# A change to a kernel

A Trainium2 kernel in raw Bass. Each change is traced through the code before it is run; then its result is given, and at the end why.

## The inputs

From the reference program:

~~~python
kernel_name = 'mk_sandwich_d1_jaxref_r8_9cdc19'
_drawn_inputs = setup_inputs
def setup_inputs(seed: int=0):
    np.random.seed(seed)
    _w = jnp.asarray
    def _L0_attn_setup():
        import jax, jax.numpy as jnp
        import numpy as np
        EPS = 1e-08
        def rms_norm(x, scale):
            d = x.shape[-1]
            norm = jnp.linalg.norm(x, ord=2, axis=-1, keepdims=True)
            rms = norm * d ** (-0.5)
            return scale * (x / (rms + EPS))
        key = jax.random.key(seed)
        ks = jax.random.split(key, 4)
        B, N, C, H = (2, 256, 128, 16)
        hd = C // H
        x = jax.random.normal(ks[0], (B, N, C), dtype=jnp.float32)
        Wqkv = jax.random.normal(ks[1], (C, 3 * C), dtype=jnp.float32) * C ** (-0.5)
        Wproj = jax.random.normal(ks[2], (C, C), dtype=jnp.float32) * C ** (-0.5)
        bproj = jnp.zeros((C,), dtype=jnp.float32)
        q_scale = jnp.ones((hd,), dtype=jnp.float32)
        k_scale = jnp.ones((hd,), dtype=jnp.float32)
        return {'x': x, 'Wqkv': Wqkv, 'Wproj': Wproj, 'bproj': bproj, 'q_scale': q_scale, 'k_scale': k_scale}
    _L0_attn_in = _L0_attn_setup()
    def _L0_ffn_setup():
        import jax, jax.numpy as jnp
        import numpy as np
        E, K = (8, 2)
        DM, DE = (128, 352)
        B, S = (1, 256)
        EPS = 1e-06
        def _rmsnorm(x, w):
            var = jnp.mean(jnp.square(x), axis=-1, keepdims=True)
            return x * jax.lax.rsqrt(var + EPS) * w
        key = jax.random.key(seed)
        kx, kg, k1, k2, k3 = jax.random.split(key, 5)
        def kaiming_uniform(k, shape, fan_in):
            bound = 1.0 / np.sqrt(fan_in)
            return jax.random.uniform(k, shape, jnp.float32, -bound, bound)
        return {'x': jax.random.normal(kx, (B, S, DM), jnp.float32), 'gate_w': kaiming_uniform(kg, (E, DM), DM), 'rms_w': jnp.ones((DM,), jnp.float32), 'W1': kaiming_uniform(k1, (E, DE, DM), DE * DM), 'W2': kaiming_uniform(k2, (E, DE, DM), DE * DM), 'W3': kaiming_uniform(k3, (E, DM, DE), DM * DE)}
    _L0_ffn_in = _L0_ffn_setup()
    _d = {'L0_attn_x': _L0_attn_in['x'], 'L0_attn_Wqkv': _L0_attn_in['Wqkv'], 'L0_attn_Wproj': _L0_attn_in['Wproj'], 'L0_attn_bproj': _L0_attn_in['bproj'], 'L0_attn_q_scale': _L0_attn_in['q_scale'], 'L0_attn_k_scale': _L0_attn_in['k_scale'], 'L0_ffn_gate_w': _L0_ffn_in['gate_w'], 'L0_ffn_rms_w': _L0_ffn_in['rms_w'], 'L0_ffn_W1': _L0_ffn_in['W1'], 'L0_ffn_W2': _L0_ffn_in['W2'], 'L0_ffn_W3': _L0_ffn_in['W3']}
    _x0 = _d['L0_attn_x']
    _d['L0_attn_x'] = jax.random.normal(jax.random.fold_in(jax.random.key(seed), 1), (4, 512, 128), dtype=_x0.dtype)
    del _x0
    return _d
def setup_inputs(seed=0):
    import zlib
    import numpy as np
    out = dict(_drawn_inputs(seed))
    spreads = {'L0_attn_bproj': (0.0, 0.1),
     'L0_attn_q_scale': (1.0, 0.2),
     'L0_attn_k_scale': (1.0, 0.2),
     'L0_ffn_rms_w': (1.0, 0.6)}
    factors = {'L0_ffn_gate_w': 47.621, 'L0_ffn_W1': 44.297, 'L0_ffn_W2': 43.579, 'L0_ffn_W3': 43.438}
    for name, (base, spread) in spreads.items():
        noise = np.random.default_rng([zlib.crc32(name.encode()), seed]).standard_normal(out[name].shape)
        drawn = base * np.exp(spread * noise) if base else spread * noise
        out[name] = jnp.asarray(drawn.astype(out[name].dtype))
    for name, factor in factors.items():
        out[name] = (out[name] * factor).astype(out[name].dtype)
    return out
~~~

## The kernel

This version passes the check below. Parts that the changes do not touch are left out, as marked.

~~~python
import concourse.bass as bass
from concourse import mybir
from contextlib import ExitStack
F32 = mybir.dt.float32
F16 = mybir.dt.float16
U32 = mybir.dt.uint32
ALU = mybir.AluOpType
ACT = mybir.ActivationFunctionType
AX = mybir.AxisListType
P = 128
B, N, C = 4, 512, 128
T = N // P
H, HD = 16, 8
G = H // 4
E, DE = 8, 352
PARTS = [(0, 128), (128, 128), (256, 96)]
TILES = E * len(PARTS)
UNITS = G * T
# ... lines 19 to 37 stand in the diff
        return self.base + self.names.index(name)
class Steps:
    def __init__(self, eng, sem, b, per):
        self.eng, self.sem, self.b, self.per, self.n = eng, sem, b, per, 0
    def do(self, instruction):
        self.n += 1
        assert self.n <= self.per
        instruction.then_inc(self.sem, 1)
    def wait(self):
        self.eng.wait_ge(self.sem, self.b * self.per + self.n)
def layers(nc, x, wqkv, wproj, bproj, q_scale, k_scale, gate_wT, rms_w, w1T, w2T, w3T, out):
    with ExitStack() as ctx:
        def sb(name, shape, dt=F32):
            return ctx.enter_context(nc.sbuf_tensor(name, shape, dt))
        def sem(name):
            return ctx.enter_context(nc.semaphore(name))
        stream = sb("stream", [P, B * T, C])
        wqkv_sb = sb("wqkv_sb", [P, 3 * C])
# ... lines 56 to 60 left out
        qks = sb("qks", [P, H * HD])
        w_raw = sb("w_raw", [P, 2, E * DE])
        w_hi = sb("w_hi", [P, 2, E * DE], F16)
        w_lo = sb("w_lo", [P, 2, E * DE], F16)
        w3 = sb("w3", [P, E, 3, C])
        gw = sb("gw", [P, E])
        gw_hi = sb("gw_hi", [P, E], F16)
        gw_lo = sb("gw_lo", [P, E], F16)
        ident = sb("ident", [P, P])
        ident16 = sb("ident16", [P, P], F16)
        expert_no = sb("expert_no", [P, E])
        half = sb("half", [P, T * 2 * H])
        neg_half = sb("neg_half", [P, T])
        qks_neg = sb("qks_neg", [P, H * HD])
        qks_max = sb("qks_max", [P, 1])
# ... lines 76 to 81 stand in the diff
        var_eps = sb("var_eps", [P, T])
        rstd = sb("rstd", [P, T])
        xn = sb("xn", [P, T, C])
        xnT = sb("xnT", [P, N])
        qkv = sb("qkv", [P, T, 3 * C])
        squares = sb("squares", [P, T, 2 * C])
# ... lines 88 to 92 left out
        qn = sb("qn", [P, T * H, HD])
        kn = sb("kn", [P, T, H * HD])
        kw = sb("kw", [P, T * H, HD])
        stack = sb("stack", [P, 2, T * H, 2, 2, HD], F16)
        qkT = sb("qkT", [P, 2 * G, N], F16)
        v_ext = sb("v_ext", [P, T * H, 32])
        PR = 8
        probs = sb("probs", [P, PR, N])
        oT = sb("oT", [P, N])
        recip = sb("recip", [P, T, 4])
        attn = sb("attn", [P, T, C])
        attnT = sb("attnT", [P, N])
        z = sb("z", [P, T, C])
        zn = sb("zn", [P, T, C])
        p_stats = sb("p_stats", [P, T, 6])
        p_moments = sb("p_moments", [P, T, 2])
        p_var = sb("p_var", [P, T])
# ... lines 110 to 116 stand in the diff
        logit = sb("logit", [P, T, E])
        top = sb("top", [P, T, E])
        top_at = sb("top_at", [P, T, E], U32)
        top_no = sb("top_no", [P, T, 2])
        gap = sb("gap", [P, T])
        e2 = sb("e2", [P, T])
        e_sum = sb("e_sum", [P, T])
        e_inv = sb("e_inv", [P, T])
        w_top = sb("w_top", [P, 2, T])
        w_a = sb("w_a", [P, T, E])
        w_b = sb("w_b", [P, T, E])
        route = sb("route", [P, B, T * E])
        route_now = sb("route_now", [P, T * E])
        th = sb("th", [P, 2, N])
        act2 = sb("act2", [P, 2, N])
        HR = 3
        hid = sb("hid", [P, HR, N])
        acc = sb("acc", [P, T, C])
        f_stats = sb("f_stats", [P, T, 6])
        f_moments = sb("f_moments", [P, T, 2])
        f_var = sb("f_var", [P, T])
        f_rstd = sb("f_rstd", [P, T])
# ... lines 139 to 148 stand in the diff
            sem(n) for n in ("ident_zero", "ident", "ident16", "constants", "v_zero"))
        s_c = sem("constant_steps")
        s_split = sem("weights_split")
        s_full, s_free = sem("misc_full"), sem("misc_free")
# ... lines 153 to 163 stand in the diff
        s_route_now = sem("route_now")
# ... lines 165 to 170 stand in the diff
            return ap[:, bass.ds(b * T + t, 1), :].rearrange("p a c -> p (a c)")
        def batch_of(ap, b):
            if isinstance(b, int):
                return ap[:, b, :]
            return ap[:, bass.ds(b, 1), :].rearrange("p a n -> p (a n)")
        def some(b):
            return not isinstance(b, int) or b > 0
        def iterations(eng, run):
            run(None, None, 0)
            run(0, None, 1)
            with eng.Fori(1, B - 1) as b:
                run(b, b - 1, b + 1)
            run(B - 1, B - 2, None)
            run(None, B - 1, None)
        @block.sync
# ... lines 186 to 192 stand in the diff
            sp.dma_start(wproj_sb[:, :], wproj).then_inc(s_attn_w, 16)
            sp.dma_start(bproj_sb[:, :], bproj).then_inc(s_attn_w, 16)
            sp.dma_start(rms_sb[:, :], rms_w).then_inc(s_attn_w, 16)
            sp.dma_start(gw[:, :], gate_wT).then_inc(s_ffn_w, 16)
            sp.dma_start(w_raw[:, 0, :], w1T).then_inc(s_ffn_w, 16)
            sp.dma_start(w_raw[:, 1, :], w2T).then_inc(s_ffn_w, 16)
            for i, (first, rows_i) in enumerate(PARTS):
                sp.dma_start(w3[0:rows_i, :, i, :],
                             w3T[:, first:first + rows_i, :].rearrange("e p m -> p e m")).then_inc(s_w3, 16)
            def store(b):
                sp.wait_ge(s_result, b + 1)
                dst = out[b] if isinstance(b, int) else out[bass.ds(b, 1)].rearrange("a n c -> (a n) c")
                sp.dma_start(dst.rearrange("(t p) c -> p t c", p=P), result[:, :, :]).then_inc(s_out, 16)
            def run(att, ffn, prep):
# ... lines 207 to 218 stand in the diff
            pool.iota(expert_no[:, :], [[1, E]], base=0, channel_multiplier=0,
                      allow_small_or_imprecise_dtypes=True).then_inc(s_const, 1)
            pool.memset(v_ext[:, :, :], 0.0).then_inc(s_vzero, 1)
# ... lines 222 to 228 stand in the diff
            def run(att, ffn, prep):
                if prep is not None:
                    norm_power(prep, s_var, s_rstd, var_eps, rstd, 0, 1)
                    pool.wait_ge(s_msq, prep + 1)
                    pool.tensor_tensor(rms[:, :], msq[:, :], half[:, :], ALU.pow).then_inc(s_rms, 1)
                    if some(prep):
                        pool.wait_ge(s_pv, prep * UNITS)
                    pool.wait_ge(s_free, Uses(att, True)["qkv3"] + 1)
                    pool.tensor_tensor(held_pool[:, :], half[:, 0:1], half[:, 0:1], ALU.mult)
                    for t in range(T):
                        ins = pool.tensor_copy(v_ext[:, t * H:(t + 1) * H, 0:HD],
# ... lines 240 to 257 stand in the diff
                for t in range(T):
# ... lines 259 to 264 stand in the diff
                    ins = transposes(misc, lambda t: xn[:, t, :], ident)
                elif name.startswith("qkv"):
                    t = int(name[3:])
                    fill(uses, name)
                    ins = pe.matmul(misc[:, 0:3 * C], xnT[:, t * P:(t + 1) * P], wqkv_sb[:, :],
                                    start=True, stop=True)
                elif name.startswith("stack"):
                    t = int(name[5:])
                    pe.wait_ge(s_stack, prep + 1)
                    fill(uses, name)
                    for qk in range(2):
                        for g in range(G):
                            at = (qk * G + g) * P
                            src = stack[:, qk, t * H + 4 * g:t * H + 4 * g + 4, :, :, :]
                            ins = pe.transpose(misc16[:, at:at + P],
                                               src.rearrange("p h a b c -> p (h a b c)"), ident16[:, :])
                elif name.startswith("oT"):
                    g = int(name[2:])
                    pe.wait_ge(s_o, att * G + g + 1)
                    fill(uses, name)
                    ins = transposes(misc, lambda t: oT[:, t * P:(t + 1) * P], ident)
                elif name == "aT":
                    fill(uses, name)
                    pe.wait_ge(s_free, uses["oT3"] + 1)
                    ins = transposes(misc, lambda t: attn[:, t, :], ident)
                elif name == "proj":
                    fill(uses, name)
                    pe.wait_ge(s_free, uses["aT"] + 1)
                    for t in range(T):
                        ins = pe.matmul(misc[:, t * C:(t + 1) * C], attnT[:, t * P:(t + 1) * P],
                                        wproj_sb[:, :], start=True, stop=True)
                elif name == "yT":
                    pe.wait_ge(s_y, att + 1)
                    fill(uses, name)
                    for s in range(2):
                        for t in range(T):
                            at = s * N + t * P
                            ins = pe.transpose(misc16[:, at:at + P], y_split[:, s, t, :], ident16[:, :])
                elif name == "logits":
                    fill(uses, name)
                    now = batch_of(yT, att)
                    for t in range(T):
                        for i, (s, w) in enumerate(((0, gw_hi), (0, gw_lo), (1, gw_hi), (1, gw_lo))):
                            at = s * N + t * P
                            ins = pe.matmul(misc[:, t * E:(t + 1) * E], yT_static(at), w[:, :],
                                            start=i == 0, stop=i == 3)
# ... lines 311 to 326 stand in the diff
                pe.wait_ge(s_exp, b * 4 * UNITS + 4 * u + 4)
                if u == 0:
                    pe.wait_ge(s_v, b + 1)
                if m == 0 and (g > 0 or some(b)):
                    pe.wait_ge(s_o, b * G + g)
                for j in range(4):
                    ins = pe.matmul(o_bank[32 * j:32 * j + 32, :], v_ext[:, m * H + 4 * g + j, :],
# ... lines 334 to 357 stand in the diff
            def run(att, ffn, prep):
                nonlocal y_now
                if att is None and ffn is None:
                    uses = Uses(None, True)
                    for name in PREP_USES:
# ... lines 363 to 368 stand in the diff
                    y_now = batch_of(yT, att)
                if ffn is not None:
# ... lines 371 to 406 stand in the diff
                    if name == "qkv0" and some(prep):
                        act.wait_ge(s_v, prep)
                    t = int(name[3:])
                    copy_out(uses, name, qkv[:, t, :], misc[:, 0:3 * C])
                elif name.startswith("stack"):
                    t = int(name[5:])
                    copy_out(uses, name, qkT[:, :, t * P:(t + 1) * P],
                             misc16.rearrange("p (a n) -> p a n", n=P))
                elif name == "aT":
# ... lines 416 to 422 stand in the diff
                    if u >= 2:
# ... lines 424 to 452 stand in the diff
                                misc_use(name, uses, att, prep)
                        if s == SLOTS - 1:
                            act.wait_ge(s_gap, att + 1)
                            act.activation(e2[:, :], gap[:, :], ACT.Exp).then_inc(s_e2, 1)
            iterations(act, run)
# ... lines 458 to 463 stand in the diff
                                        op0=ALU.mult, op1=ALU.mult))
            c.wait()
            c.do(v.tensor_scalar(qks_neg[:, :], qks[:, :], -1.0, None, ALU.mult))
            c.wait()
            c.do(v.tensor_tensor(squares[:, 0, 0:P], qks[:, :], qks_neg[:, :], ALU.max))
            c.wait()
            c.do(v.reduce_max(qks_max[:, :], squares[:, 0, 0:P], AX.X))
            c.wait()
            c.do(v.tensor_scalar(shift0[:, :], qks_max[:, :], -float(HD), SAFE, ALU.mult, ALU.add))
            c.wait()
# ... lines 474 to 480 stand in the diff
                    c.do(v.tensor_copy(gw_hi[:, :], gw[:, :]))
                    c.wait()
                    c.do(v.tensor_tensor(gw_lo[:, :], gw[:, :], gw_hi[:, :], ALU.subtract))
# ... lines 484 to 486 left out
            def moments_of(st, src, s_mom, mom, var, ready):
                for t in range(T):
                    st.do(v.bn_stats(s_mom[:, t, :], src(t)))
                st.wait()
                st.do(v.tensor_copy(held_dve[:, :], half[:, 0:1]))
                for t in range(T):
                    st.do(v.bn_aggr(mom[:, t, :], s_mom[:, t, :]))
                st.wait()
                v.tensor_scalar(var[:, :], mom[:, :, 1], LN_EPS, None, ALU.add).then_inc(ready, 1)
# ... lines 496 to 499 left out
            def prep_ln(b):
                st = Steps(dve, s_prep, b, PREP_STEPS)
                dve.wait_ge(s_x if some(b) else s_x0, 16)
                moments_of(st, lambda t: tile_of(stream, b, t), stats, moments, var_eps, s_var)
                return st
            def prep_xn(b, st):
                dve.wait_ge(s_rstd, b + 1)
                for t in range(T):
                    ins = v.tensor_scalar(xn[:, t, :], tile_of(stream, b, t), moments[:, t, 0:1],
# ... lines 509 to 511 left out
                st.wait()
                ins.then_inc(s_xn, 1)
            def prep_squares(b, st, uses):
                dve.wait_ge(s_free, uses["qkv3"] + 1)
                st.do(v.tensor_tensor(squares[:, :, :], qkv[:, :, 0:2 * C], qkv[:, :, 0:2 * C], ALU.mult))
                st.wait()
                st.do(v.reduce_sum(ssq[:, :], squares[:, :, :].rearrange("p t (h c) -> p (t h) c", c=HD), AX.X))
                st.wait()
                v.tensor_scalar(msq[:, :], ssq[:, :], 1.0 / HD, None, ALU.mult).then_inc(s_msq, 1)
            def prep_norm(b, st):
                dve.wait_ge(s_rms, b + 1)
                st.do(v.tensor_scalar(rms_eps[:, :], rms[:, :], QK_EPS, None, ALU.add))
                st.wait()
                st.do(v.reciprocal(inv[:, :], rms_eps[:, :]))
                st.wait()
                by_head = inv[:, :].rearrange("p (t h a) -> p t h a", t=T, a=1)
                for dst, first, h0 in ((qn[:, :, :].rearrange("p (t h) c -> p t h c", t=T), 0, 0),
                                       (kn[:, :, :].rearrange("p t (h c) -> p t h c", c=HD), C, H)):
# ... lines 530 to 556 stand in the diff
                v.reciprocal(recip[:, :, :], view[:, :, :, HD]).then_inc(s_attn, 1)
                dve.wait_ge(s_attn, b * G + g + 1)
                v.tensor_tensor(attn[:, :, 32 * g:32 * g + 32].rearrange("p t (j c) -> p t j c", c=HD),
# ... lines 560 to 566 stand in the diff
                v.tensor_tensor(z[:, :, :], misc[:, :].rearrange("p (t c) -> p t c", t=T),
                                spread(bproj_sb[:, :].rearrange("p (a c) -> p a c", a=1), 1, T),
                                ALU.add).then_inc(s_free, 1)
                dve.wait_ge(s_free, uses["proj"] + 1)
                moments_of(st, lambda t: z[:, t, :], p_stats, p_moments, p_var, s_pvar)
                return st
            def post_x1(b, st):
                dve.wait_ge(s_prstd, 3 * b + 1)
                normalised(st, lambda t: zn[:, t, :], lambda t: z[:, t, :], p_moments, p_rstd)
                st.wait()
                for t in range(T):
                    st.do(v.tensor_tensor(x1[:, t, :], tile_of(stream, b, t), zn[:, t, :], ALU.add))
                st.wait()
                moments_of(st, lambda t: x1[:, t, :], p_stats, p_moments, p_var, s_pvar)
            def post_xin(b, st):
                dve.wait_ge(s_prstd, 3 * b + 2)
# ... lines 583 to 598 stand in the diff
                st.wait()
                v.tensor_tensor(y_split[:, 1, :, :], y[:, :, :], y_split[:, 0, :, :],
                                ALU.subtract).then_inc(s_y, 1)
            def post_top(b, st, uses):
                dve.wait_ge(s_full, uses["logits"] + 1)
                v.tensor_copy(logit[:, :, :], misc[:, 0:T * E].rearrange("p (t e) -> p t e", t=T)
                              ).then_inc(s_free, 1)
                dve.wait_ge(s_free, uses["logits"] + 1)
                st.do(v.tensor_copy(held_dve[:, :], half[:, 0:1]))
                for t in range(T):
                    st.do(v.max(top[:, t, :], logit[:, t, :]))
                st.wait()
                v.tensor_tensor(gap[:, :], top[:, :, 1], top[:, :, 0], ALU.subtract).then_inc(s_gap, 1)
                for t in range(T):
                    st.do(v.max_index(top_at[:, t, :], top[:, t, :], logit[:, t, :]))
                st.wait()
                st.do(v.tensor_copy(top_no[:, :, :], top_at[:, :, 0:2]))
            def post_route(b, st):
                dve.wait_ge(s_e2, b + 1)
                st.do(v.tensor_scalar(e_sum[:, :], e2[:, :], 1.0, None, ALU.add))
                st.wait()
                st.do(v.reciprocal(e_inv[:, :], e_sum[:, :]))
                st.wait()
                st.do(v.tensor_scalar(w_top[:, 0, :], e_inv[:, :], 0.5, None, ALU.mult))
                st.wait()
                st.do(v.tensor_tensor(w_top[:, 1, :], w_top[:, 0, :], e2[:, :], ALU.mult))
                st.wait()
                for n, dst in enumerate((w_a, w_b)):
                    for t in range(T):
                        st.do(v.tensor_scalar(dst[:, t, :], expert_no[:, :], top_no[:, t, n:n + 1],
                                              w_top[:, n, t:t + 1], ALU.is_equal, ALU.mult))
                st.wait()
                st.do(v.tensor_tensor(batch_of(route, b), w_a[:, :, :].rearrange("p t e -> p (t e)"),
# ... lines 632 to 676 stand in the diff
            def run(att, ffn, prep):
                if att is None and ffn is None:
                    st = prep_ln(prep)
# ... lines 680 to 726 stand in the diff
           L0_ffn_gate_w, L0_ffn_rms_w, L0_ffn_W1, L0_ffn_W2, L0_ffn_W3):
    import numpy as np
    import concourse.bacc as bacc
    from concourse.bass_utils import run_bass_kernel_spmd
    def rows(a, repeat=1):
        return np.ascontiguousarray(np.broadcast_to(np.tile(np.asarray(a), repeat), (P, a.shape[0] * repeat)))
    arrays = {
        "x": np.ascontiguousarray(L0_attn_x),
        "wqkv": np.ascontiguousarray(L0_attn_Wqkv),
        "wproj": np.ascontiguousarray(L0_attn_Wproj),
        "bproj": rows(L0_attn_bproj),
        "q_scale": rows(L0_attn_q_scale, H),
        "k_scale": rows(L0_attn_k_scale, H),
# ... lines 740 to 752 left out
~~~

## The check

Each version is built for the chip and then run in the instruction-level simulator with its race detector on. The run must end, and the outputs must be finite and agree with the reference within bounds. A version can fail by a data race, a semaphore race, a deadlock, NaN or inf, wrong values, a read of memory that it has not written, or a refusal by the build. The simulator fills memory that was never written with NaN and refuses most reads of bytes that still belong to an earlier tile. The race detector takes semaphore waits and drains, with what follows from them, as order. Queue order serves between TensorE's matmuls and transposes, except in the row-tile case below; on another engine it does not order a compute instruction's write after an earlier compute instruction's read, whatever the distance. It also counts as data races, when nothing orders them, two engines on one PSUM bank and 32-partition quadrant, reads included; two matmuls from different row tiles of one tiling mode into one bank and quadrant; and two Pool instructions in which different Q7 cores both read or both write the same 16 partitions, the cores being counted from each operand's start partition. A wait on an engine's compute instruction covers its earlier compute instructions. Most reads of SBUF or PSUM bytes last written under another tensor's name are refused, padding included.

## Change 1, to the kernel above

~~~diff
--- before.py
+++ after.py
@@ -19,19 +19,25 @@
 SLOTS = TILES
 SAFE = 80.0
 LN_EPS, QK_EPS, FFN_EPS = 1e-5, 1e-8, 1e-6
-MISC = {2: ["xT"], 3: ["qkv0"], 4: ["qkv1"], 5: ["oT0", "qkv2"], 6: ["qkv3"], 9: ["oT1"], 13: ["oT2"],
+MISC = {1: ["xT"], 2: ["qkv0"], 3: ["qkv1"], 4: ["qkv2"], 5: ["oT0", "qkv3"], 9: ["oT1"], 13: ["oT2"],
         16: ["stack0"], 17: ["oT3", "stack1"], 18: ["aT", "stack2"], 19: ["proj", "stack3"],
         22: ["yT"], 23: ["logits"]}
+PREP_LN, PREP_XN, PREP_SQUARES, PREP_NORM, PREP_LOW = 0, 1, 6, 12, 14
+POST_Z, POST_X1, POST_XIN, POST_Y, POST_TOP = 19, 20, 21, 22, 23
 PREP_USES = ["xT", "qkv0", "qkv1", "qkv2", "qkv3", "stack0", "stack1", "stack2", "stack3"]
 ALL_USES = [name for slot in sorted(MISC) for name in MISC[slot]]
 POST_USES = [name for name in ALL_USES if name not in PREP_USES]
 N_PREP, N_ALL = len(PREP_USES), len(ALL_USES)
+CREDIT = 3
+def upto(n):
+    return n + CREDIT
 def spread(ap, axis, n):
     shape = list(ap.shape)
     shape[axis] = n
     return ap.broadcast_to(shape)
 class Uses:
     def __init__(self, b, prep):
+        self.alone = b is None
         self.base = 0 if b is None else b * N_ALL + N_PREP
         self.names = PREP_USES if b is None else ALL_USES if prep else POST_USES
     def __getitem__(self, name):
@@ -76,6 +82,7 @@
         shift0 = sb("shift0", [P, 1])
         shift = sb("shift", [P, 1])
         held_dve = sb("held_dve", [P, 1])
+        warm = sb("warm", [P, 1])
         held_pool = sb("held_pool", [P, 1])
         stats = sb("stats", [P, T, 6])
         moments = sb("moments", [P, T, 2])
@@ -110,7 +117,9 @@
         p_rstd = sb("p_rstd", [P, T])
         x1 = sb("x1", [P, T, C])
         xin = sb("xin", [P, T, C])
-        xin_sq = sb("xin_sq", [P, T, C])
+        xin_ms = sb("xin_ms", [P, 3, T])
+        y_rstd = sb("y_rstd", [P, T])
+        ffn_eps = sb("ffn_eps", [P, T])
         y = sb("y", [P, T, C])
         y_split = sb("y_split", [P, 2, T, C], F16)
         yT = sb("yT", [P, B, 2 * N], F16)
@@ -139,10 +148,15 @@
         fn = sb("fn", [P, T, C])
         result = sb("result", [P, T, C])
         bank = [ctx.enter_context(nc.psum_tensor(f"bank{i}", [P, N], F32)) for i in range(8)]
-        SR = 3
-        score = bank[0:SR]
-        o_bank, up, gate, down, misc = bank[3:8]
-        misc16 = misc[:, :].bitcast(F16)
+        o_bank, misc = bank[2], bank[7]
+        def score_banks(ffn):
+            return bank[0:2] if ffn is not None else bank[0:2] + bank[3:5]
+        up_banks = bank[3:5]
+        def gate_banks(att):
+            return bank[5:6] if att is not None else [bank[5], bank[0]]
+        def down_banks(att):
+            return bank[6:7] if att is not None else [bank[6], bank[1]]
+        s_wqkv = sem("wqkv_in")
         s_x0, s_x, s_small, s_attn_w, s_ffn_w, s_w3 = (
             sem(n) for n in ("x0_in", "x_in", "small_in", "attn_w_in", "ffn_w_in", "w3_in"))
         s_id0, s_ident, s_ident16, s_const, s_vzero = (
@@ -153,11 +167,13 @@
         s_prep = sem("prep_steps")
         s_var, s_rstd = sem("prep_var"), sem("prep_rstd")
         s_xn, s_msq, s_rms = sem("xn_ready"), sem("msq_ready"), sem("rms_ready")
+        s_qkn, s_high = sem("qk_normed"), sem("high_parts")
         s_stack, s_v = sem("stack_ready"), sem("v_ready")
         s_qk, s_exp, s_pv, s_o, s_attn = (
             sem(n) for n in ("scores_done", "probs_done", "pv_done", "o_copied", "attn_steps"))
         s_post, s_pvar, s_prstd, s_y = (
             sem(n) for n in ("post_steps", "post_var", "post_rstd", "y_ready"))
+        s_ms = sem("mean_square_steps")
         s_gap, s_e2 = sem("gap_ready"), sem("e2_ready")
         s_up, s_gate, s_tanh, s_act, s_hid, s_dn, s_comb = (
             sem(n) for n in ("up_done", "gate_done", "tanh_done", "act_done", "hid_done", "down_done", "combined"))
@@ -165,6 +181,10 @@
         s_fin, s_fvar, s_frstd, s_result, s_out = (
             sem(n) for n in ("final_steps", "final_var", "final_rstd", "result_ready", "out_written"))
         block = ctx.enter_context(nc.Block())
+        def misc_bank(name, att):
+            if att is None and name != "xT":
+                return bank[int(name[-1]) + (4 if name.startswith("stack") else 0)]
+            return misc
         def tile_of(ap, b, t):
             if isinstance(b, int):
                 return ap[:, b * T + t, :]
@@ -186,7 +206,7 @@
         def _(sp):
             rows = x.rearrange("b (t p) c -> p (b t) c", p=P)
             sp.dma_start(stream[:, 0:T, :], rows[:, 0:T, :]).then_inc(s_x0, 16)
-            sp.dma_start(wqkv_sb[:, :], wqkv).then_inc(s_attn_w, 16)
+            sp.dma_start(wqkv_sb[:, :], wqkv).then_inc(s_wqkv, 16)
             sp.dma_start(qs_sb[:, :], q_scale).then_inc(s_small, 16)
             sp.dma_start(ks_sb[:, :], k_scale).then_inc(s_small, 16)
             sp.dma_start(stream[:, T:B * T, :], rows[:, T:B * T, :]).then_inc(s_x, 16)
@@ -207,12 +227,13 @@
                 if ffn is not None:
                     store(ffn)
             iterations(sp, run)
-            sp.wait_ge(s_out, 16 * B)
+            sp.wait_ge(s_out, upto(16 * B))
         @block.gpsimd
         def _(pool):
             pool.memset(ident[:, :], 0.0).then_inc(s_id0, 1)
             pool.memset(neg_half[:, :], -0.5).then_inc(s_const, 1)
             pool.memset(half[:, :], 0.5).then_inc(s_const, 1)
+            pool.memset(ffn_eps[:, :], FFN_EPS).then_inc(s_const, 1)
             pool.wait_ge(s_id0, 1)
             pool.affine_select(out=ident[:, :], in_=ident[:, :], compare_op=ALU.not_equal, fill=1.0,
                                base=0, pattern=[[-1, P]], channel_multiplier=1).then_inc(s_ident, 1)
@@ -222,7 +243,7 @@
             pool.wait_ge(s_vzero, 1)
             pool.memset(v_ext[:, :, HD:HD + 1], 1.0).then_inc(s_vzero, 1)
             pool.wait_ge(s_vzero, 2)
-            pool.wait_ge(s_const, 3)
+            pool.wait_ge(s_const, 4)
             def norm_power(b, ready, done, src, dst, n, of):
                 pool.wait_ge(ready, b * of + n + 1)
                 pool.tensor_tensor(dst[:, :], src[:, :], neg_half[:, :], ALU.pow).then_inc(done, 1)
@@ -240,18 +261,29 @@
                                                qkv[:, t, 2 * C:3 * C].rearrange("p (h c) -> p h c", c=HD))
                     ins.then_inc(s_v, 1)
                 if att is not None:
-                    for n in range(3):
-                        norm_power(att, s_pvar, s_prstd, p_var, p_rstd, n, 3)
+                    for n in range(2):
+                        norm_power(att, s_pvar, s_prstd, p_var, p_rstd, n, 2)
+                    st = Steps(pool, s_ms, att, 3)
+                    pool.wait_ge(s_prstd, att * 3 + 2)
+                    st.do(pool.tensor_tensor(xin_ms[:, 0, :], p_rstd[:, :], p_rstd[:, :], ALU.mult))
+                    st.wait()
+                    st.do(pool.tensor_tensor(xin_ms[:, 1, :], xin_ms[:, 0, :], p_moments[:, :, 1], ALU.mult))
+                    st.wait()
+                    st.do(pool.tensor_tensor(xin_ms[:, 2, :], xin_ms[:, 1, :], ffn_eps[:, :], ALU.add))
+                    st.wait()
+                    pool.tensor_tensor(y_rstd[:, :], xin_ms[:, 2, :], neg_half[:, :], ALU.pow).then_inc(s_prstd, 1)
                 if ffn is not None:
                     norm_power(ffn, s_fvar, s_frstd, f_var, f_rstd, 0, 1)
             iterations(pool, run)
         @block.tensor
         def _(pe):
             pe.wait_ge(s_ident, 1)
-            pe.wait_ge(s_attn_w, 64)
+            pe.wait_ge(s_wqkv, 16)
             pe.wait_ge(s_ident16, 1)
             def fill(uses, name):
                 n = uses[name]
+                if uses.alone:
+                    n = min(n, 1)
                 if not isinstance(n, int) or n > 0:
                     pe.wait_ge(s_free, n)
             def transposes(dst, src, what):
@@ -259,6 +291,8 @@
                     ins = pe.transpose(dst[:, t * P:(t + 1) * P], src(t), what[:, :])
                 return ins
             def misc_use(name, uses, att, prep):
+                misc = misc_bank(name, att)
+                misc16 = misc[:, :].bitcast(F16)
                 if name == "xT":
                     pe.wait_ge(s_xn, prep + 1)
                     fill(uses, name)
@@ -311,16 +345,16 @@
                 ins.then_inc(s_full, 1)
             def yT_static(at):
                 return y_now[:, at:at + P]
-            def scores(b, u, pair):
+            def scores(b, u, pair, banks):
                 g, m = divmod(u, T)
                 for j in (2 * pair, 2 * pair + 1):
                     n = 4 * u + j
-                    if n >= SR:
-                        pe.wait_ge(s_exp, b * 4 * UNITS + n - SR + 1)
+                    if n >= len(banks):
+                        pe.wait_ge(s_exp, b * 4 * UNITS + n - len(banks) + 1)
                     elif some(b):
                         pe.wait_ge(s_exp, b * 4 * UNITS)
                     r = slice(32 * j, 32 * j + 32)
-                    pe.matmul(score[n % SR][:, :], qkT[r, G + g, m * P:(m + 1) * P], qkT[r, g, :],
+                    pe.matmul(banks[n % len(banks)][:, :], qkT[r, G + g, m * P:(m + 1) * P], qkT[r, g, :],
                               start=True, stop=True).then_inc(s_qk, 1)
             def weighted(b, u):
                 g, m = divmod(u, T)
@@ -334,24 +368,23 @@
                                     probs[:, (4 * u + j) % PR, :], start=m == 0, stop=m == T - 1,
                                     skip_group_check=True)
                 ins.then_inc(s_pv, 1)
-            def expand(b, k, which, y_b):
+            def expand(b, k, which, y_b, banks):
                 e, i = divmod(k, len(PARTS))
                 at, rows = e * DE + PARTS[i][0], PARTS[i][1]
-                dst, done, used = ((up, s_up, s_act), (gate, s_gate, s_hid))[which]
-                if k > 0 or some(b):
-                    pe.wait_ge(used, b * TILES + k)
+                dst, done, used = banks[k % len(banks)], (s_up, s_gate)[which], (s_act, s_hid)[which]
+                pe.wait_ge(used, upto(b * TILES + k + 1 - len(banks)))
                 hi, lo = (w[:, which, at:at + rows] for w in (w_hi, w_lo))
                 pe.matmul(dst[0:rows, :], hi, y_b[:, 0:N], start=True, stop=False)
                 pe.matmul(dst[0:rows, :], hi, y_b[:, N:2 * N], start=False, stop=False)
                 pe.matmul(dst[0:rows, :], lo, y_b[:, 0:N], start=False, stop=True).then_inc(done, 1)
-            def contract(b, k):
+            def contract(b, k, banks):
                 e, i = divmod(k, len(PARTS))
                 rows = PARTS[i][1]
-                pe.wait_ge(s_hid, b * TILES + k + 1)
-                if i == 0 and (e > 0 or some(b)):
-                    pe.wait_ge(s_comb, b * E + e)
-                for t in range(T):
-                    ins = pe.matmul(down[:, t * C:(t + 1) * C], hid[0:rows, k % HR, t * P:(t + 1) * P],
+                pe.wait_ge(s_hid, upto(b * TILES + k + 1))
+                if i == 0:
+                    pe.wait_ge(s_comb, upto(b * E + e + 1 - len(banks)))
+                for t in range(T):
+                    ins = pe.matmul(banks[e % len(banks)][:, t * C:(t + 1) * C], hid[0:rows, k % HR, t * P:(t + 1) * P],
                                     w3[0:rows, e, i, :], start=i == 0 and t == 0,
                                     stop=i == len(PARTS) - 1, skip_group_check=True)
                 ins.then_inc(s_dn, 1)
@@ -363,6 +396,7 @@
                         misc_use(name, uses, None, prep)
                     return
                 uses = Uses(att, prep is not None) if att is not None else None
+                s_banks, g_banks, d_banks = score_banks(ffn), gate_banks(att), down_banks(att)
                 if att is not None:
                     before = Uses(att - 1, True) if some(att) else Uses(None, True)
                     pe.wait_ge(s_free, before["stack3"] + 1)
@@ -371,36 +405,42 @@
                     y_ffn = batch_of(yT, ffn)
                     if att is None:
                         pe.wait_ge(s_free, Uses(ffn, False)["yT"] + 1)
+                        pe.wait_ge(s_exp, B * 4 * UNITS)
                 for s in range(SLOTS):
                     if att is not None and s < UNITS:
-                        scores(att, s, 0)
+                        scores(att, s, 0, s_banks)
                     if ffn is not None:
-                        expand(ffn, s, 0, y_ffn)
-                        expand(ffn, s, 1, y_ffn)
+                        expand(ffn, s, 0, y_ffn, up_banks)
+                        expand(ffn, s, 1, y_ffn, g_banks)
                     if att is not None and s < UNITS:
-                        scores(att, s, 1)
+                        scores(att, s, 1, s_banks)
                     if att is not None and 1 <= s <= UNITS:
                         weighted(att, s - 1)
                     if ffn is not None and s >= 1:
-                        contract(ffn, s - 1)
+                        contract(ffn, s - 1, d_banks)
                     if att is not None:
                         if ffn is None and s == UNITS + 1:
+                            pe.wait_ge(s_attn_w, 48)
                             pe.wait_ge(s_split, 4)
                             pe.wait_ge(s_w3, 48)
                         for name in MISC.get(s, ()):
                             if name in uses.names:
                                 misc_use(name, uses, att, prep)
                 if ffn is not None:
-                    contract(ffn, SLOTS - 1)
+                    contract(ffn, SLOTS - 1, d_banks)
             y_now = None
             iterations(pe, run)
         @block.scalar
         def _(act):
+            act.wait_ge(s_const, 4)
+            act.activation(warm[:, :], half[:, 0:1], ACT.Exp)
             act.wait_ge(s_c, 6)
             def copy_out(uses, name, dst, src):
                 act.wait_ge(s_full, uses[name] + 1)
                 act.activation(dst, src, ACT.Copy).then_inc(s_free, 1)
             def misc_use(name, uses, att, prep):
+                misc = misc_bank(name, att)
+                misc16 = misc[:, :].bitcast(F16)
                 if name == "xT":
                     copy_out(uses, name, xnT[:, :], misc[:, :])
                 elif name.startswith("qkv"):
@@ -416,7 +456,18 @@
                     copy_out(uses, name, attnT[:, :], misc[:, :])
                 elif name == "yT":
                     copy_out(uses, name, batch_of(yT, att), misc16)
-            def exps(b, u, pair):
+            def high_parts(b):
+                act.wait_ge(s_qkn, b + 1)
+                for dst, src in ((stack[:, 0, :, 0, :, :], qn), (stack[:, 1, :, :, 0, :], kw)):
+                    ins = act.activation(dst, spread(src[:, :, :].rearrange("p n (a c) -> p n a c", a=1), 2, 2),
+                                         ACT.Copy)
+                ins.then_inc(s_high, 1)
+            def o_copy(b, g, uses):
+                act.wait_ge(s_pv, b * UNITS + (g + 1) * T)
+                if g > 0:
+                    act.wait_ge(s_full, uses[f"oT{g - 1}"] + 1)
+                act.activation(oT[:, :], o_bank[:, :], ACT.Copy).then_inc(s_o, 1)
+            def exps(b, u, pair, banks):
                 for j in (2 * pair, 2 * pair + 1):
                     n = 4 * u + j
                     act.wait_ge(s_qk, b * 4 * UNITS + n + 1)
@@ -424,29 +475,33 @@
                         act.wait_ge(s_pv, b * UNITS + u - 1)
                     elif some(b):
                         act.wait_ge(s_pv, b * UNITS)
-                    act.activation(probs[:, n % PR, :], score[n % SR][:, :], ACT.Exp,
+                    act.activation(probs[:, n % PR, :], banks[n % len(banks)][:, :], ACT.Exp,
                                    bias=shift[:, :]).then_inc(s_exp, 1)
             def tanh(b, k):
                 rows = PARTS[k % len(PARTS)][1]
                 act.wait_ge(s_up, b * TILES + k + 1)
-                if k >= 2:
-                    act.wait_ge(s_act, b * TILES + k - 1)
-                elif some(b):
-                    act.wait_ge(s_act, b * TILES)
-                act.activation(th[0:rows, k % 2, :], up[0:rows, :], ACT.Tanh, scale=0.5).then_inc(s_tanh, 1)
+                act.wait_ge(s_act, upto(b * TILES + k - 1))
+                act.activation(th[0:rows, k % 2, :], up_banks[k % 2][0:rows, :], ACT.Tanh, scale=0.5).then_inc(s_tanh, 1)
             def run(att, ffn, prep):
                 if att is None and ffn is None:
                     for name in PREP_USES:
+                        if name == "stack0":
+                            high_parts(prep)
                         misc_use(name, Uses(None, True), None, prep)
                     return
                 uses = Uses(att, prep is not None) if att is not None else None
+                s_banks = score_banks(ffn)
                 for s in range(SLOTS):
                     if att is not None and s < UNITS:
-                        exps(att, s, 0)
+                        exps(att, s, 0, s_banks)
                     if ffn is not None:
                         tanh(ffn, s)
                     if att is not None and s < UNITS:
-                        exps(att, s, 1)
+                        exps(att, s, 1, s_banks)
+                    if prep is not None and s == PREP_NORM + 1:
+                        high_parts(prep)
+                    if att is not None and s >= 4 and s % T == 0 and s // T <= G:
+                        o_copy(att, s // T - 1, uses)
                     if att is not None:
                         for name in MISC.get(s, ()):
                             if name in uses.names:
@@ -458,6 +513,8 @@
         @block.vector
         def _(dve):
             v = dve
+            for start in (s_act, s_hid, s_dn, s_comb, s_out):
+                dve.sem_inc(start, CREDIT)
             c = Steps(dve, s_c, 0, 100)
             dve.wait_ge(s_small, 32)
             c.do(v.scalar_tensor_tensor(out=qks[:, :], in0=qs_sb[:, :], scalar=HD ** -0.5, in1=ks_sb[:, :],
@@ -474,7 +531,7 @@
             c.do(v.tensor_scalar(shift[:, :], shift0[:, :], 0.0, None, ALU.min))
             dve.wait_ge(s_ident, 1)
             v.tensor_copy(ident16[:, :], ident[:, :]).then_inc(s_ident16, 1)
-            dve.wait_ge(s_const, 3)
+            dve.wait_ge(s_const, 4)
             def split_weights(n):
                 if n == 0:
                     dve.wait_ge(s_ffn_w, 48)
@@ -530,27 +587,19 @@
                     st.do(v.tensor_tensor(dst, qkv[:, :, first:first + C].rearrange("p t (h c) -> p t h c", c=HD),
                                           spread(by_head[:, :, h0:h0 + H, :], 3, HD), ALU.mult))
                 st.wait()
-                st.do(v.tensor_tensor(kw[:, :, :].rearrange("p (t h) c -> p t (h c)", t=T), kn[:, :, :],
-                                      spread(qks[:, :].rearrange("p (a n) -> p a n", a=1), 1, T), ALU.mult))
-            def prep_stack(b, st):
-                st.wait()
+                v.tensor_tensor(kw[:, :, :].rearrange("p (t h) c -> p t (h c)", t=T), kn[:, :, :],
+                                spread(qks[:, :].rearrange("p (a n) -> p a n", a=1), 1, T),
+                                ALU.mult).then_inc(s_qkn, 1)
+            def prep_low(b, st):
+                dve.wait_ge(s_high, b + 1)
                 q2 = spread(qn[:, :, :].rearrange("p n (a c) -> p n a c", a=1), 2, 2)
                 k2 = spread(kw[:, :, :].rearrange("p n (a c) -> p n a c", a=1), 2, 2)
                 q_hi, q_lo = stack[:, 0, :, 0, :, :], stack[:, 0, :, 1, :, :]
                 k_hi, k_lo = stack[:, 1, :, :, 0, :], stack[:, 1, :, :, 1, :]
-                st.do(v.tensor_copy(q_hi, q2))
-                st.do(v.tensor_copy(k_hi, k2))
-                st.wait()
                 st.do(v.tensor_tensor(q_lo, q2, q_hi, ALU.subtract))
-                st.wait()
                 v.tensor_tensor(k_lo, k2, k_hi, ALU.subtract).then_inc(s_stack, 1)
                 assert st.n == PREP_STEPS, st.n
-            PREP_STEPS = 9 + 3 + 2 + 2 + 2 + 1 + 3
-            def o_copy(b, g, uses):
-                dve.wait_ge(s_pv, b * UNITS + (g + 1) * T)
-                if g > 0:
-                    dve.wait_ge(s_full, uses[f"oT{g - 1}"] + 1)
-                v.tensor_copy(oT[:, :], o_bank[:, :]).then_inc(s_o, 1)
+            PREP_STEPS = 9 + 3 + 2 + 2 + 2 + 1
             def o_norm(b, g, uses):
                 dve.wait_ge(s_full, uses[f"oT{g}"] + 1)
                 view = misc[:, :].rearrange("p (t j c) -> p t j c", t=T, c=32)
@@ -560,7 +609,7 @@
                                 view[:, :, :, 0:HD],
                                 spread(recip[:, :, :].rearrange("p t (j a) -> p t j a", a=1), 3, HD),
                                 ALU.mult).then_inc(s_free, 1)
-            POST_STEPS = 3 + (2 * 2 + 2 + 2) * T + 2 + (T + 1) + (2 * T + 1) + (4 + 2 * T + 1)
+            POST_STEPS = 3 + (2 * 2 + 2 + 2) * T + (T + 1) + (2 * T + 1) + (4 + 2 * T + 1)
             def post_z(b, uses):
                 st = Steps(dve, s_post, b, POST_STEPS)
                 dve.wait_ge(s_full, uses["proj"] + 1)
@@ -583,16 +632,10 @@
                 normalised(st, lambda t: xin[:, t, :], lambda t: x1[:, t, :], p_moments, p_rstd)
                 for t in range(T):
                     st.do(v.tensor_copy(tile_of(stream, b, t), x1[:, t, :]))
-                st.wait()
-                st.do(v.tensor_tensor(xin_sq[:, :, :], xin[:, :, :], xin[:, :, :], ALU.mult))
-                st.wait()
-                st.do(v.reduce_sum(e_sum[:, :], xin_sq[:, :, :], AX.X))
-                st.wait()
-                v.tensor_scalar(p_var[:, :], e_sum[:, :], 1.0 / C, FFN_EPS, ALU.mult, ALU.add).then_inc(s_pvar, 1)
             def post_y(b, st):
                 dve.wait_ge(s_prstd, 3 * b + 3)
                 for t in range(T):
-                    st.do(v.scalar_tensor_tensor(out=y[:, t, :], in0=xin[:, t, :], scalar=p_rstd[:, t:t + 1],
+                    st.do(v.scalar_tensor_tensor(out=y[:, t, :], in0=xin[:, t, :], scalar=y_rstd[:, t:t + 1],
                                                  in1=rms_sb[:, :], op0=ALU.mult, op1=ALU.mult))
                 st.wait()
                 st.do(v.tensor_copy(y_split[:, 0, :, :], y[:, :, :]))
@@ -632,45 +675,40 @@
                                       w_b[:, :, :].rearrange("p t e -> p (t e)"), ALU.add))
                 assert st.n == POST_STEPS, st.n
                 st.wait()
-            def hidden(b, k):
+            def hidden(b, k, banks):
                 rows = PARTS[k % len(PARTS)][1]
                 dve.wait_ge(s_tanh, b * TILES + k + 1)
-                if k >= 2:
-                    dve.wait_ge(s_hid, b * TILES + k - 1)
-                elif some(b):
-                    dve.wait_ge(s_hid, b * TILES)
+                dve.wait_ge(s_hid, upto(b * TILES + k - 1))
                 v.scalar_tensor_tensor(out=act2[0:rows, k % 2, :], in0=th[0:rows, k % 2, :], scalar=1.0,
-                                       in1=up[0:rows, :], op0=ALU.add, op1=ALU.mult).then_inc(s_act, 1)
-                dve.wait_ge(s_act, b * TILES + k + 1)
+                                       in1=up_banks[k % 2][0:rows, :], op0=ALU.add,
+                                       op1=ALU.mult).then_inc(s_act, 1)
+                dve.wait_ge(s_act, upto(b * TILES + k + 1))
                 dve.wait_ge(s_gate, b * TILES + k + 1)
-                if k >= HR:
-                    dve.wait_ge(s_dn, b * TILES + k - HR + 1)
-                elif some(b):
-                    dve.wait_ge(s_dn, b * TILES)
-                v.tensor_tensor(hid[0:rows, k % HR, :], act2[0:rows, k % 2, :], gate[0:rows, :],
-                                ALU.mult).then_inc(s_hid, 1)
-            def combine(b, e):
-                dve.wait_ge(s_dn, b * TILES + (e + 1) * len(PARTS))
+                dve.wait_ge(s_dn, upto(b * TILES + k + 1 - HR))
+                v.tensor_tensor(hid[0:rows, k % HR, :], act2[0:rows, k % 2, :],
+                                banks[k % len(banks)][0:rows, :], ALU.mult).then_inc(s_hid, 1)
+            def combine(b, e, banks):
+                dve.wait_ge(s_dn, upto(b * TILES + (e + 1) * len(PARTS)))
                 if e == 0:
                     dve.wait_ge(s_route_now, b + 1)
                 else:
-                    dve.wait_ge(s_comb, b * E + e)
+                    dve.wait_ge(s_comb, upto(b * E + e))
                 for t in range(T):
                     before = xin if e == 0 else acc
-                    ins = v.scalar_tensor_tensor(out=acc[:, t, :], in0=down[:, t * C:(t + 1) * C],
+                    ins = v.scalar_tensor_tensor(out=acc[:, t, :],
+                                                 in0=banks[e % len(banks)][:, t * C:(t + 1) * C],
                                                  scalar=route_now[:, t * E + e:t * E + e + 1],
                                                  in1=before[:, t, :], op0=ALU.mult, op1=ALU.add)
                 ins.then_inc(s_comb, 1)
             FIN_STEPS = 9 + 4
             def final(b):
-                dve.wait_ge(s_comb, (b + 1) * E)
+                dve.wait_ge(s_comb, upto((b + 1) * E))
                 st = Steps(dve, s_fin, b, FIN_STEPS)
                 moments_of(st, lambda t: acc[:, t, :], f_stats, f_moments, f_var, s_fvar)
                 dve.wait_ge(s_frstd, b + 1)
                 normalised(st, lambda t: fn[:, t, :], lambda t: acc[:, t, :], f_moments, f_rstd)
                 st.wait()
-                if some(b):
-                    dve.wait_ge(s_out, 16 * b)
+                dve.wait_ge(s_out, upto(16 * b))
                 for t in range(T):
                     ins = v.tensor_tensor(result[:, t, :], fn[:, t, :], tile_of(stream, b, t), ALU.add)
                 ins.then_inc(s_result, 1)
@@ -680,47 +718,46 @@
                     prep_xn(prep, st)
                     prep_squares(prep, st, Uses(None, True))
                     prep_norm(prep, st)
-                    prep_stack(prep, st)
+                    prep_low(prep, st)
                     return
                 uses = Uses(att, prep is not None) if att is not None else None
                 if ffn is not None:
                     v.tensor_copy(route_now[:, :], batch_of(route, ffn)).then_inc(s_route_now, 1)
+                g_banks, d_banks = gate_banks(att), down_banks(att)
                 for s in range(SLOTS):
+                    if ffn is not None and s >= 4 and (s - 4) % len(PARTS) == 0:
+                        combine(ffn, (s - 4) // len(PARTS), d_banks)
                     if prep is not None:
-                        if s == 0:
+                        if s == PREP_LN:
                             st_prep = prep_ln(prep)
-                        elif s == 1:
+                        elif s == PREP_XN:
                             prep_xn(prep, st_prep)
-                        elif s == 7:
+                        elif s == PREP_SQUARES:
                             prep_squares(prep, st_prep, uses)
-                        elif s == 14:
+                        elif s == PREP_NORM:
                             prep_norm(prep, st_prep)
-                        elif s == 15:
-                            prep_stack(prep, st_prep)
+                        elif s == PREP_LOW:
+                            prep_low(prep, st_prep)
                     if ffn is not None:
-                        hidden(ffn, s)
-                        if s >= 4 and (s - 4) % len(PARTS) == 0:
-                            combine(ffn, (s - 4) // len(PARTS))
-                    elif att is not None and s in (3, 6):
+                        hidden(ffn, s, g_banks)
+                    elif s in (3, 6):
                         split_weights((s - 3) // 3)
                     if att is not None:
-                        if s >= 4 and s % T == 0 and s // T <= G:
-                            o_copy(att, s // T - 1, uses)
                         if s >= 5 and s % T == 1 and s // T <= G:
                             o_norm(att, s // T - 1, uses)
-                        if s == 19:
+                        if s == POST_Z:
                             st_post = post_z(att, uses)
-                        elif s == 20:
+                        elif s == POST_X1:
                             post_x1(att, st_post)
-                        elif s == 21:
+                        elif s == POST_XIN:
                             post_xin(att, st_post)
-                        elif s == 22:
+                        elif s == POST_Y:
                             post_y(att, st_post)
-                        elif s == 23:
+                        elif s == POST_TOP:
                             post_top(att, st_post, uses)
                             post_route(att, st_post)
                 if ffn is not None:
-                    combine(ffn, E - 1)
+                    combine(ffn, E - 1, d_banks)
                     final(ffn)
             iterations(dve, run)
 def kernel(L0_attn_x, L0_attn_Wqkv, L0_attn_Wproj, L0_attn_bproj, L0_attn_q_scale, L0_attn_k_scale,
~~~

### Trace

**Step 1. The diff in order.**
- MISC slots move: xT to 1, qkv0 to qkv3 to 2 to 5. Named prep and post slots, CREDIT = 3, `upto`, `alone` appear.
- New SBUF tensors `warm`, `xin_ms`, `y_rstd`, `ffn_eps`. `xin_sq` goes.
- PSUM: o = bank 2, misc = 7, up = 3 and 4. Scores use 0, 1 (plus 3, 4 without ffn); gate 5 (plus 0 without att); down 6 (plus 1 without att).
- New semaphores `s_wqkv`, `s_qkn`, `s_high`, `s_ms`. `misc_bank` spreads the lone prep over banks 0 to 7.
- Pool: a fourth `s_const` increment, and y_rstd computed from p_rstd and p_moments.
- PE: waits become `upto(...)`, and banks become arguments.
- ACT: warm activation, `high_parts`, and `o_copy` taken from DVE.
- DVE: credits, `prep_low`, a shorter `post_xin`, `post_y` on y_rstd, and combine at the head of the slot.

**Step 2. Lone prep.** xT is use 0 in bank 7. qkv0 to qkv3 take banks 0 to 3, and stack0 to stack3 take 4 to 7. `n = min(n, 1)` makes every later use wait for s_free >= 1, the xT copy. That supplies xnT and frees bank 7 for stack3. ACT alone increments s_free here, in order. PE then waits for `before["stack3"] + 1` = 9 before the first attention, so all eight banks are free. This holds.

**Step 3. Bank changes between iterations.** Attention 0 scores in banks 0, 1, 3, 4. With att=1, ffn=0, PE's first score waits for s_exp >= 64 before any expand, so up banks 3 and 4 are clear. For the last ffn, b=3, PE waits for s_exp >= 256 before gate takes bank 0 and down takes bank 1.

Gate k=0 there waits for only 72+1-2 = 71 hid products, while bank 5 held tile 71, the 72nd. Is it clear? PE's earlier `contract(ffn, SLOTS - 1, d_banks)` waited for 72. Down e=0 waits for 23 combines where 24 are needed, but its wait for s_hid count 73 covers DVE's earlier combine. Both orders stand through those other waits.

**Step 4. Credits.** For b=0, up k=0 waits for 2, k=1 for 3, k=2 for 4; gate k=0 waits for 3. One `sem_inc` of 3 comes first on DVE. PE's first s_dn increment follows s_hid >= 4, which comes after the credits. The ring distances at b>0 are right: up k=0 needs 24b-1 acts, hid k=0 needs 24b-2 contracts.

s_out gets 3 before its DMAs, and the final wait is 67. The Trainium skill's DMA page asks that a DMA semaphore be 0 at first DMA use and be waited at multiples of 16. Here all waits reach the full counts plus 3, so the arithmetic holds. Whether the builder objects is not shown.

**Step 5. Progress through the slots.** DVE s=4 combine(0) needs contracts 0 to 2; contract(2) is PE slot 3 and needs nothing from hidden(4). qkv3 at slot 5 follows oT0, freed by DVE's o_norm at s=5, and prep_squares waits at s=6. prep_norm at s=12 gives s_qkn, ACT's high_parts at s=13 gives s_high, prep_low at s=14 gives s_stack, and PE uses it in slot 16. o_copy(g) on ACT at slot 4(g+1) follows exps(s,1); PE's weighted(s-1) in that slot does not await it. No cycle appears.

**Step 6. Stack and oT.** ACT's rewrite of `stack` comes after ACT's own s_full wait for the earlier stack3. DVE's rewrite of qn and kw comes after the earlier s_high wait. PREP_STEPS is 9+3+2+2+2+1, with kw and the two high copies removed and q_lo kept; k_lo signals s_stack. oT is overwritten only after s_full for the prior transposes, or for aT across batches.

**Step 7. Pool's y_rstd.** s_const reaches 4 with neg_half, half, ffn_eps, expert_no, so ffn_eps and half are written before use. s_pvar now gets two increments per batch (post_z, post_x1), matching `range(2)` and `of` = 2; s_prstd gets 2+1 = 3. Each RAW on xin_ms has an s_ms wait. All operands are SBUF. The value is var·rstd² + FFN_EPS, the mean square of the normalised rows up to rounding.

**Step 8. Waits removed with the xin_sq block.** The removed lines began with `st.wait()` after `post_xin`'s normalisation and stream copies. Before, y's s_prstd 3b+3 followed a DVE p_var built from xin_sq, so it followed xin. What orders the xin write before `post_y` now?

`post_xin` waits for s_prstd 3b+2, then writes xin[t] through `normalised` and copies x1 to stream. `post_y` waits for s_prstd 3b+3 and reads `in0=xin[:, t, :]`. Pool gives 3b+3 from p_rstd and p_moments alone, released by s_pvar from post_x1. Nothing in that chain comes after xin.

**Step 9. Does other DVE work close it?** With ffn present, at s=22 hidden(22) stands between and waits for s_act of an instruction issued after `post_xin`; that wait covers xin.

With att=0, ffn=None, prep=1, DVE after `post_xin` at s=21 reaches s=22 with no combine, no hidden, no prep slot, split_weights only at 3 and 6, and o_norm ended at 17. `post_y` follows directly. Its first `st.wait()` stands after the four reads of xin. The body of `normalised` is left out, but post_x1 and final both add `st.wait()` after calling it, and POST_STEPS counts only its T writes.

So eight instructions (four xin writes, four copies) precede the reads with no wait on any of them. The skill's VectorE page says the drain does not make a same-engine read-after-write safe. It did find one intervening op enough in its measurement, so the numbers may come out right, but on this engine the check takes only waits and drains, with what follows from them, as order.

**Step 10. Remaining places.** POST_STEPS drops the same two steps as the code. s_attn_w 48 covers wproj, bproj and rms_w, awaited by PE at slot 17 before proj; DVE's post_z inherits it through s_full. The warm tensor is never read.

**Step 11. Forecast.** The first expected fault is the unordered DVE write of xin against `post_y`'s read in the attention-only iteration, certain in issue structure on every schedule. The credit on s_out is a lesser doubt. A data race is forecast.

Verdict before the run: it fails with a data race (chance of passing: 15 in 100).

### Result

The version failed with a data race.

~~~text
RaceCondition: Single-core race (core 0)
READ(xin) without proper synchronization with prior op WRITE(xin) which is DVE instruction #99, but this READ is only synchronized with DVE instructions through #98.
Prior Instruction I-3818 : DVE TensorScalarPtr wait:S[post_rstd]>=2 out=[dt.float32@xin_set:[[512, 128], [1, 128]]] in=[dt.float32@x1_set:[[512, 128], [1, 128]], dt.float32@p_moments_set:[[8, 128], [1, 1]], dt.float32@p_rstd_set:[[4, 128], [1, 1]]] op0=AluOpType.subtract reverse0=False op1=AluOpType.mult reverse1=False apply_transpose=False is_tensor_scalar_addr=False is_scalar_tensor_tensor=False is_tensor_tensor_scan=False negate_second_output=False  update:S[post_steps]++1
Current Instruction I-3827 : DVE TensorScalarPtr wait:S[post_rstd]>=3 out=[dt.float32@y_set:[[512, 128], [1, 128]]] in=[dt.float32@xin_set:[[512, 128], [1, 128]], dt.float32@y_rstd_set:[[4, 128], [1, 1]], dt.float32@rms_sb_set:[[128, 128], [1, 128]]] op0=AluOpType.mult reverse0=False op1=AluOpType.mult reverse1=False apply_transpose=False is_tensor_scalar_addr=False is_scalar_tensor_tensor=True is_tensor_tensor_scan=False negate_second_output=False  update:S[post_steps]++1
~~~

## Trying a fix

Steps 8 and 9 found this fault: I-3818 is a `post_xin` write of `xin`, DVE #99, and I-3827 is the `post_y` read, synchronised only through #98. The removed `st.wait()` must return; inside `post_y` it covers every `xin` write on every path.

~~~diff
--- before.py
+++ after.py
@@ -635,4 +635,5 @@
             def post_y(b, st):
                 dve.wait_ge(s_prstd, 3 * b + 3)
+                st.wait()
                 for t in range(T):
                     st.do(v.scalar_tensor_tensor(out=y[:, t, :], in0=xin[:, t, :], scalar=y_rstd[:, t:t + 1],
~~~

The wait asks `s_post` for all steps issued so far, so the four `xin` writes and the four stream copies finish before `post_y` reads. It adds no step, so `POST_STEPS` stays right, and it awaits only earlier DVE work, so it cannot deadlock. The run stopped in the attention-only iteration, so the credits, the bank changes and the DMA count on `s_out` are still untested in later iterations; their arithmetic appears sound. Chance of passing: 84 in 100.

The patched version passed the check.

The run confirms that the wait removes the race and that the credits and bank changes pass; the patched version was not run on a chip. It cures the fault and keeps the change. The four stream copies must now also finish before the reads, as they had to before the change. The forecast's "four `xin` writes" is an inference, since `normalised` is left out. The iteration follows from the message: its waits `S[post_rstd]>=2` and `S[post_rstd]>=3` are `3 * b + 2` and `3 * b + 3` at `b` = 0, and attention on batch 0 runs only in `run(0, None, 1)`.

## Why change 1 failed

The deciding rule is in the race report and in the Trainium skill's VectorE page: DVE order does not make a same-engine read-after-write safe. Before the change, the `st.wait()` ahead of `xin_sq` protected these lines, and the third `s_prstd` count followed from `xin` as well.

That page also measured one intervening op as enough, and here at least the four copies intervene. Harm on a chip is therefore unsettled and not run.

The trace in hindsight. Step 8 decided it, by asking what still orders the `xin` write once the block and its `st.wait()` were gone; step 9 found the iteration without `hidden`. Both hold. Step 9 rested on the left-out body of `normalised`, inferred from its callers and `POST_STEPS`; the race report bears it out.

The patched version keeps the `s_out` credit doubted in step 4, so the build and simulator accept it. The DMA page's advice of 0 at first use remains not tried on a chip.

To carry over. When a change moves the computation behind a semaphore count to other inputs, list each buffer that the old count ordered by way of its inputs, and check that a wait or an explicit drain, or queue order where it serves between TensorE instructions, still covers each later read or overwrite, same-engine ones included, in every iteration, above all the one with least other work.
